# A change to a kernel

A Trainium2 kernel in raw Bass. Each change is traced through the code before it is run; then its result is given, and at the end why.

## The inputs

The reference program's inputs, by name, type and shape:

~~~text
x: float32 [8, 128, 128]
ctx_768: float32 [8, 128, 96]
mask_BxS_bf1: bool [8, 128]
mask_BxS2_bf1: bool [8, 128]
mask_BxS2_bk0: bool [8, 128]
L0_attn_Wq: float32 [128, 1024]
L0_attn_Wk: float32 [128, 1024]
L0_attn_Wv: float32 [128, 1024]
L0_attn_Wo: float32 [1024, 128]
L0_xattn_Wq: float32 [128, 512]
L0_xattn_Wk: float32 [96, 512]
L0_xattn_Wv: float32 [96, 512]
L0_xattn_Wout: float32 [512, 128]
L0_xattn_bout: float32 [128]
L0_ffn_router_w: float32 [8, 128]
L0_ffn_w1: float32 [8, 128, 512]
L0_ffn_b1: float32 [8, 512]
L0_ffn_w2: float32 [8, 512, 128]
L0_ffn_b2: float32 [8, 128]
L1_attn_Wq: float32 [16, 128, 64]
L1_attn_Wk: float32 [16, 128, 64]
L1_attn_Wv: float32 [16, 128, 64]
L1_attn_proj_w: float32 [128, 1024]
L1_attn_proj_b: float32 [128]
L1_xattn_Wq: float32 [128, 128]
L1_xattn_Wk: float32 [96, 128]
L1_xattn_Wv: float32 [96, 128]
L1_xattn_W_film_in: float32 [128, 256]
L1_xattn_b_film_in: float32 [256]
L1_xattn_W_film_out: float32 [128, 256]
L1_xattn_b_film_out: float32 [256]
L1_xattn_g_norm_in: float32 [128]
L1_xattn_b_norm_in: float32 [128]
L1_xattn_g_norm_out: float32 [128]
L1_xattn_b_norm_out: float32 [128]
L1_xattn_g_ffn: float32 [128]
L1_xattn_b_ffn: float32 [128]
L1_xattn_W1: float32 [128, 512]
L1_xattn_b1: float32 [512]
L1_xattn_W2: float32 [512, 128]
L1_xattn_b2: float32 [128]
L1_xattn_log_dt: float32 [128]
L1_xattn_A_re: float32 [128, 64]
L1_xattn_A_im: float32 [128, 64]
L1_xattn_C_re: float32 [128, 64]
L1_xattn_C_im: float32 [128, 64]
L1_xattn_D_skip: float32 [128]
L1_xattn_mod_gate: float32 []
L1_ffn_wqkv: float32 [2, 128, 1536]
L1_ffn_q_scale: float32 [2, 64]
L1_ffn_k_scale: float32 [2, 64]
L1_ffn_wo: float32 [2, 512, 128]
L1_ffn_ln_g: float32 [2, 128]
L1_ffn_ln_b: float32 [2, 128]
L1_ffn_w1: float32 [2, 128, 682]
L1_ffn_b1: float32 [2, 682]
L1_ffn_w2: float32 [2, 341, 128]
L1_ffn_b2: float32 [2, 128]
L2_attn_Wq: float32 [128, 128]
L2_attn_bq: float32 [128]
L2_attn_Wk: float32 [128, 128]
L2_attn_bk: float32 [128]
L2_attn_Wv: float32 [128, 128]
L2_attn_bv: float32 [128]
L2_attn_Wo: float32 [128, 128]
L2_attn_bo: float32 [128]
L2_attn_rel_k_emb: float32 [257, 8]
L2_attn_rel_v_emb: float32 [257, 8]
L2_xattn_Wq: float32 [128, 128]
L2_xattn_Wk: float32 [96, 128]
L2_xattn_Wv: float32 [96, 128]
L2_xattn_Wo: float32 [128, 128]
L2_ffn_gate_w: float32 [128, 8]
L2_ffn_w1: float32 [8, 128, 512]
L2_ffn_w2: float32 [8, 512, 128]
L3_attn_Wq_down: float32 [128, 1024]
L3_attn_Wk_down: float32 [128, 1024]
L3_attn_Wv_down: float32 [128, 1024]
L3_attn_Wq_up_c: float32 [64, 4]
L3_attn_Wq_up_e: float32 [64, 4]
L3_attn_Wk_up_c: float32 [64, 4]
L3_attn_Wk_up_e: float32 [64, 4]
L3_attn_Wv_up: float32 [64, 8]
L3_attn_Wc: float32 [128, 128]
L3_xattn_ln_x_g: float32 [96]
L3_xattn_ln_x_b: float32 [96]
L3_xattn_ln_l_g: float32 [128]
L3_xattn_ln_l_b: float32 [128]
L3_xattn_qn_g: float32 [64]
L3_xattn_kn_g: float32 [64]
L3_xattn_Wq: float32 [128, 128]
L3_xattn_Wkv: float32 [256, 96]
L3_xattn_Wlkv: float32 [256, 128]
L3_xattn_Wo: float32 [128, 128]
L3_xattn_bo: float32 [128]
L3_ffn_w_g: float32 [128, 8]
L3_ffn_c_fc: float32 [8, 128, 512]
L3_ffn_c_proj: float32 [8, 512, 128]
~~~

## The kernel

This version passes the check below. Parts that the changes do not touch are left out, as marked.

~~~python
import itertools
from contextlib import ExitStack
import numpy as np
import concourse.bass as bass
from concourse import mybir
LAYERS = (0, 1, 2, 3, 4, 5, 6, 7, 8, 9, 10, 11)
ALU = mybir.AluOpType
ACT = mybir.ActivationFunctionType
F32 = mybir.dt.float32
BF16 = mybir.dt.bfloat16
AX_X = mybir.AxisListType.X
ds = bass.ds
P = 128
B = 8
PAIRS = B // 2
D = 128
# ... lines 17 to 21 left out
    def __init__(self, sem, names, base=0):
        self.sem, self.names, self.now, self.base = sem, list(names), 0, base
        self.last_turn, self.left_out = None, []
        assert len(set(self.names)) == len(self.names)
    def leave_out(self, turn, names):
        self.last_turn, self.left_out = turn, [n for n in names if n in self.names]
# ... lines 28 to 42 left out
    def at(self, name, it=0):
        place = self.names.index(name)
        if isinstance(it, int) and it == self.last_turn:
            place -= sum(n in self.left_out for n in self.names[:place])
        return (it + 1) * len(self.names) + (self.base + place + 1)
class Core:
    def __init__(self, nc, ctx):
        self.nc, self.ctx, self.counts = nc, ctx, {}
        self.ln_sem = {n: self.sem(f"ln_{n}") for n in ("dve", "pool", "pe", "act")}
        self.tables_loaded = 0
        self.ln_passed = dict.fromkeys(self.ln_sem, 0)
    def sbuf(self, name, shape, dt=F32):
        return self.ctx.enter_context(self.nc.sbuf_tensor(name, shape, dt))
    def sem(self, name):
        return self.ctx.enter_context(self.nc.semaphore(name))
    def marks(self, name, names):
        return Marks(self.sem(name), names)
    def count(self, name):
        if name not in self.counts:
            self.counts[name] = Count(self.sem(name))
        self.counts[name].base = self.counts[name].raised
        return self.counts[name]
    def loop_marks(self, name, names, loops):
        count = self.count(name)
# ... lines 67 to 77 left out
        for _ in range(n):
# ... lines 79 to 81 left out
        for _ in range(n):
            self.nc.tensor.matmul(self.ps[bank][:, :], self.ident_bf[:, :], self.key_bias[:, 0:BANK], start=True, stop=True)
    def load_table(self, func):
        self.tables_loaded += 1
        place = self.tables_loaded % 8
        self.nc.scalar.activation(self.unused[:, place:place + 1], self.ones[:, 0:1], func)
# ... lines 88 to 92 left out
    def __init__(self, tensor):
        self.tensor, self.at = tensor, 0
    def take(self, *shape):
        n = int(np.prod(shape))
        ap = self.tensor[:, self.at:self.at + n]
        self.at += n
        assert self.at <= self.tensor.shape[1], self.at
        if len(shape) == 2:
            ap = ap.rearrange("p (a b) -> p a b", a=shape[0])
        if len(shape) == 3:
            ap = ap.rearrange("p (a b c) -> p a b c", a=shape[0], b=shape[1])
        return ap
def for_heads(bias, n=4):
    return bias.unsqueeze(1).broadcast_to([bias.shape[0], n, bias.shape[1]])
def layer_l0_xattn(core, tag, w):
    nc, ps, norm = core.nc, core.ps, NormInBlock(core, ready=2)
    next_norm = NormInBlock(core, earlier=norm)
    H, K = 8, 64
    CH = H * K // P
# ... lines 112 to 118 left out
    top, inv = c.take(2, CH), c.take(2, CH)
    o, oT = c.take(2, BANK), c.take(2 * CH, P).rearrange("p (r i) t -> p r i t", r=2)
    by_head = lambda ap: ap.rearrange("p (h k) -> p h k", k=P)
    rows = lambda n: slice(K * n, K * n + K)
    half = lambda h: slice(h * BANK, h * BANK + BANK)
    (ones_set, x_out, biased, filled, emptied, scores, tops, shifted, turned, exped, valued, inverse, normed, added) = (
        core.count(n) for n in (
            "ones_set", "x_out", "x_biased", "bank_filled", "bank_emptied", "attn_scores", "attn_tops", "attn_shifted",
            "attn_turned", "attn_exped", "attn_valued", "attn_inverse", "attn_normed", "attn_added"))
    TURNS = range(-1, B + 2)
    first = [("k", 0, 0), ("q", 0, 0), ("q", 0, 1)] + [("k", 0, i) for i in range(1, CH)]
# ... lines 130 to 307 left out
    def __init__(self, sem):
        self.sem, self.raised, self.base = sem, 0, 0
    def up(self, by=1):
        self.raised += by
        return by
    def at(self, n, by=1):
        return self.base + (n + 1) * by
class NormInBlock:
    EVENTS = ("stats", "aggr", "eps", "rstd", "xn", "turned")
    def __init__(self, core, src=None, out=None, earlier=None, ready=0, begun=0):
        self.begun, self.skipped = begun, begun + (earlier.skipped if earlier is not None else 0)
        self.core, self.nc, self.ready = core, core.nc, ready
        self.src, self.out = core.x if src is None else src, core.xn if out is None else out
        self.counts = [core.count(f"norm_{n}") for n in self.EVENTS] if earlier is None else earlier.counts
        self.stats, self.aggr, self.eps, self.rstd, self.xn, self.turned = self.counts
        behind = lambda n: 0 if earlier is None else earlier.past[n] + 2
        self.past = {n: behind(n) - (ready >= needed) for n, needed in zip(self.EVENTS, (1, 1, 1, 1, 2, 3))}
# ... lines 325 to 329 left out
    def half(self, count, h):
        return count.at(self.past_of(count) + h)
# ... lines 332 to 335 left out
        nc, core = self.nc, self.core
# ... lines 337 to 342 left out
        core, half = self.core, B // 2
# ... lines 344 to 346 left out
        core, half = self.core, B // 2
# ... lines 348 to 351 left out
        core, half = self.core, B // 2
# ... lines 353 to 358 left out
        core, nc, rows = self.core, self.nc, slice(B // 2 * h, B // 2 * (h + 1))
# ... lines 360 to 378 left out
    def pool(self, pool, h):
        core, half = self.core, B // 2
        if h == 0 and self.ready > 0:
            return
        pool.wait_ge(self.eps.sem, self.half(self.eps, h))
        rows = slice(half * h, half * h + half)
        self.nc.gpsimd.tensor_tensor(core.ln_rstd[:, rows], core.ln_ve[:, rows], core.ln_half[:, rows], ALU.pow) \
            .then_inc(self.rstd.sem, self.rstd.up())
# ... lines 387 to 393 left out
    STEPS = 2 * B
# ... lines 395 to 397 left out
    def __init__(self, core, c, wo, more=None, o=None):
        self.core, self.nc, self.wo = core, core.nc, wo
# ... lines 400 to 402 left out
        self.differed = core.count("differed")
        self.qT, self.km = c.take(B * P), c.take(4, B * P)
        self.vaug = c.take(B * 16, 9).rearrange("p (b h) d -> p b h d", h=16)
        self.shift, self.top = c.take(4, BANK), c.take(4, 4)
        self.prob = self.take_prob(c)
        m = more if more is not None else c
        self.oT, self.inv, self.o2 = m.take(BANK), self.take_inv(m), m.take(2, P)
# ... lines 410 to 481 left out
    def pe(self, pe, bias, before_scores, at_step, amid, early=()):
# ... lines 483 to 544 left out
    def dve(self, dve, amid, late, ahead, begin=False):
# ... lines 546 to 599 left out
    nc, ps, norm = core.nc, core.ps, NormInBlock(core, ready=1)
    ahead = NormInBlock(core, earlier=norm)
# ... lines 602 to 605 left out
    ones_set, keys_made, values_made, keys_out, keys_read, keys_out1, values_out, x_out, queries_made, queries_out = (
        core.count(n) for n in ("ones_set", "keys_made", "values_made", "keys_out", "keys_read",
                                                "keys_out1", "values_out", "x_out", "queries_made", "queries_out"))
    keys_dve = core.count("moved")
    half = lambda h: slice(h * BANK, h * BANK + BANK)
# ... lines 611 to 701 left out
    nc, ps, norm = core.nc, core.ps, NormInBlock(core, ready=1)
    ahead = NormTwice(core, core.xn, earlier=norm)
# ... lines 704 to 711 left out
    (ones_set, eff_made, eff_out, x_out, made, rotated, k_summed, q_summed, keys_out, values_made, values_out) = (
        core.count(n) for n in ("ones_set", "eff_made", "eff_out", "x_out", "made", "rotated",
                                                "k_summed", "q_summed", "keys_out", "values_made", "values_out"))
    keys_dve, keys_pool = core.count("moved"), core.count("keys_out1")
    half = lambda h: slice(h * BANK, h * BANK + BANK)
# ... lines 717 to 850 left out
class Link:
    def __init__(self, eng, chain):
        self.eng, self.chain, self.n = eng, chain, 0
    def __call__(self, *instructions):
        for ins in instructions:
            ins.then_inc(self.chain.sem, self.chain.up())
            self.n += 1
        self.eng.wait_ge(self.chain.sem, self.chain.at(self.n - 1))
# ... lines 859 to 862 left out
    def __init__(self, core, tag, c, w):
        self.core, self.nc, self.tag = core, core.nc, tag
        self.wr, self.tri = w.take(8), w.take(P)
        self.gates, self.val, self.prob = c.take(8, B), c.take(B, 8), c.take(B, 8)
        self.spare, self.top, self.col, self.total = c.take(B, 16), c.take(B, 8), c.take(B), c.take(B)
        self.picks, self.before = [c.take(B, 8) for _ in range(2)], [c.take(B, 8) for _ in range(2)]
        self.chain, self.scored, self.shifted, self.exped, self.picked, self.counted, self.done = (
            core.count(f"route_{n}") for n in ("chain", "logits", "shifted", "exp", "picks", "counts", "by_token"))
    def scores(self, n=0):
        at = 64 * n
# ... lines 873 to 893 left out
        link = Link(dve, self.chain)
# ... lines 895 to 905 left out
class RouteToPlaces(Route):
    CAP = int(2 * 1.25 * B * P // 8)
    CAP += CAP % 2
    FIRST, LAST = 2, 7
    TILES = -(-(LAST - FIRST) * CAP // P)
# ... lines 911 to 924 left out
        self.left, self.kept = [c.take(B, 16) for _ in range(2)], [c.take(B, 8) for _ in range(2)]
# ... lines 926 to 929 left out
    def pool(self, pool):
        self.nc.gpsimd.memset(self.lows, self.LOW).then_inc(self.cleared.sem, self.cleared.up())
        self.nc.gpsimd.memset(self.zeros, 0.0).then_inc(self.cleared.sem, self.cleared.up())
# ... lines 933 to 955 left out
        counts, kept, spots = self.by_batch(self.scores(k)), self.kept[k], self.spots[:, self.of(k), :]
        dve.wait_ge(self.counted.sem, self.counted.at(k))
        link(nc.vector.scalar_tensor_tensor(out=kept, in0=counts, scalar=self.CAP + 0.5, in1=self.picks[k],
                                            op0=ALU.is_lt, op1=ALU.mult))
# ... lines 960 to 965 left out
        nc, val, prob, kept = self.nc, self.val, self.prob, self.kept
        scores = self.by_batch(self.scores())
        link = self.link = Link(dve, self.chain)
# ... lines 969 to 988 left out
        nc, some, link = self.nc, slice(self.FIRST, self.LAST), self.link
# ... lines 990 to 994 left out
    at = width + 2 * BANK * e
    return buffer[:, at:at + BANK], buffer[:, at + BANK:at + 2 * BANK]
def mixture(core, tag, c, buffer, w1, w2, act_func, route, aside=None):
    nc, ps, x, norm = core.nc, core.ps, core.x, NormInBlock(core, ready=2, begun=3)
    other = None if aside is None else NormInBlock(core, aside, aside, earlier=norm)
    ahead = NormInBlock(core, earlier=norm if other is None else other)
# ... lines 1001 to 1006 left out
    half = lambda h: slice(h * BANK, h * BANK + BANK)
# ... lines 1008 to 1138 left out
def layer_l3_ffn(core, tag, w, w1, w2):
    nc, ps, x, norm = core.nc, core.ps, core.x, NormInBlock(core, out=core.rows[:, :, 0:D], ready=2, begun=2)
# ... lines 1141 to 1143 left out
    CAP, FIRST, LAST, TILES = route.CAP, route.FIRST, route.LAST, route.TILES
    dense = lambda experts: [(e, h) for e in experts for h in range(2)]
    jobs = dense(range(FIRST)) + [(LAST, 0)] + [(e, None) for e in range(FIRST, LAST)] + [(LAST, 1)]
    A, Z = 2 * FIRST + 1, 2 * FIRST + 1 + LAST - FIRST
# ... lines 1148 to 1159 left out
    half = lambda h: slice(h * BANK, h * BANK + BANK)
# ... lines 1161 to 1402 left out
def layer_l0_ffn(core, tag, w, w1, w2):
    nc, ps, norm = core.nc, core.ps, NormInBlock(core, ready=2, begun=3)
    E, HC = 8, 4
    CAP = int(P * 2.0 / E) + 1
# ... lines 1407 to 1417 left out
    own, left, top = c.take(P)[0:64, :], c.take(P)[0:64, :], c.take(8)[0:64, :]
# ... lines 1419 to 1604 left out
def layer_l0_attn(core, tag, w):
    nc, ps, norm = core.nc, core.ps, NormInBlock(core)
    ahead = NormInBlock(core, earlier=norm)
    CH, K = 8, 64
# ... lines 1609 to 1623 left out
    with nc.Block(tag, no_gpsimd_drain=True) as block:
# ... lines 1625 to 1702 left out
            def exps(b):
                for n in range(2):
                    act.wait_ge(tops.sem, tops.at(2 * b + n))
                    for i in range(4):
                        j = 4 * n + i
                        e = nc.scalar.activation(ek[:, j, :], ps[K_BANKS[n]][:, i * P:(i + 1) * P], ACT.Exp,
                                                 bias=top[:, b % 2, j:j + 1], accum_out=tot[:, b % 2, j:j + 1])
                    e.then_inc(exped.sem, exped.up())
# ... lines 1711 to 1731 left out
        def _(dve):
# ... lines 1733 to 1743 left out
            for s in range(B + 2):
# ... lines 1745 to 1762 left out
                if 0 <= s - 1 < B:
                    dve.wait_ge(inverse.sem, inverse.at(s - 1))
                    for n in range(2):
                        dve.wait_ge(heads_made.sem, heads_made.at(2 * (s - 1) + n))
                        nc.vector.tensor_tensor(gg[:, chunks(n), :], by_chunk(ps[G_BANKS[n]][:, :]),
                                                inv[:, (s - 1) % 2, chunks(n)].unsqueeze(2).broadcast_to([P, 4, P]),
                                                ALU.mult).then_inc(scaled.sem, scaled.up())
                if s < B:
                    dve.wait_ge(sums_made.sem, sums_made.at(2 * s))
                    nc.vector.tensor_copy(us[:, half(0)], ps[U_BANKS[0]][:, :]) \
# ... lines 1773 to 1804 stand in the diff
        return 2 * (self.TOP // 8 * (b - self.first) + r) + n
    def one_round(self, dve, b, r, free=None):
        nc, first_head = self.nc, b % self.SLOTS * self.H
        here = self.heads(b)
        src, top = (self.s[:, here], self.best0) if r == 0 else (self.left[:, here], self.best)
        for n in range(2):
            if r > 0:
                dve.wait_ge(self.removed.sem, self.removed.at(self.round_at(b, r - 1, n)))
# ... lines 1813 to 1822 left out
        if r == 0:
            nc.vector.tensor_reduce(self.nmax[:, b % self.SLOTS, :], self.best0[:, :, 0:1], AX_X, ALU.max, negate=True) \
                .then_inc(self.negated.sem, self.negated.up())
def layer_l1_attn(core, tag, w):
# ... lines 1827 to 1833 left out
    qT, kT = (c.take(2 * 16, P).rearrange("p (r s) t -> p r s t", r=2) for _ in range(2))
# ... lines 1835 to 1851 stand in the diff
    tokens = lambda ap: ap.rearrange("p (b t) -> p b t", b=2)
    rows = lambda n: slice(K * n, K * n + K)
# ... lines 1854 to 1860 stand in the diff
            "attn_shifted", "attn_valued", "attn_outs", "attn_added", "chained", "keys_made", "keys_out",
            "queries_made", "queries_out", "mean_out", "film_out", "attn_projected", "exped_left", "kept", "values_out", "inputs_ready", "differed"))
    taps = core.count("taps_stored")
    g_in, b_in = (Carve(core.beside_next.tensor[:, at:at + D]).take(D) for at in core.norm_in)
    inputs_at = core.scratch[:, D * P + 2 * B * D:D * P + 3 * B * D].rearrange("p (b d) -> p b d", b=B)
# ... lines 1866 to 1900 left out
    with nc.Block(tag, no_gpsimd_drain=True) as block:
# ... lines 1902 to 1918 left out
        def _(pool):
# ... lines 1920 to 1925 stand in the diff
                    pool.wait_ge(ahead.eps.sem, ahead.half(ahead.eps, 0))
                    nc.gpsimd.tensor_tensor(core.ln_rstd[:, 2:4], core.ln_ve[:, 2:4], core.ln_half[:, 2:4], ALU.pow) \
                        .then_inc(ahead.rstd.sem, ahead.rstd.up())
                if 0 <= n + 1 < STEPS:
                    for i in range(2):
                        part = prob[:, (n + 1) % 2, 4 * i:4 * i + 4, :]
                        pool.wait_ge(inverse.sem, inverse.at(2 * (n + 1) + i))
                        nc.gpsimd.tensor_tensor(part, part, inv[:, (n + 1) % 2, 4 * i:4 * i + 4].unsqueeze(2)
                                                .broadcast_to([P, 4, P]), ALU.mult).then_inc(scaled.sem, scaled.up())
                u = finished(n)
                if n == 5:
# ... lines 1937 to 1948 stand in the diff
                    nc.gpsimd.tensor_tensor(xs, xs, y, ALU.add).then_inc(added.sem, added.up())
# ... lines 1950 to 2116 left out
        def _(act):
# ... lines 2118 to 2129 left out
                a.then_inc(emptied.sem, emptied.up())
# ... lines 2131 to 2136 stand in the diff
                    act.wait_ge(cleared.sem, cleared.at(0))
                    for h in range(4):
                        part = slice(32 * h, 32 * h + 32)
                        a = nc.scalar.copy(by_own_head[part, :, h, :], src[part, 0:2 * P].rearrange("p (b k) -> p b k", b=2))
# ... lines 2141 to 2149 left out
            for n in TURNS:
                if 0 <= n + 1 < STEPS:
                    r = (n + 1) % 2
                    for i in range(2):
# ... lines 2154 to 2156 left out
                        for j in range(4):
                            a = nc.scalar.activation(prob[:, r, 4 * i + j, :], score_bank(n + 1, i)[:, j * P:(j + 1) * P],
                                                     ACT.Exp, bias=top[:, r, 4 * i + j:4 * i + j + 1],
                                                     accum_out=total[:, r, 4 * i + j:4 * i + j + 1])
# ... lines 2161 to 2176 stand in the diff
                        nc.scalar.activation(yT[:, :, rows(i)], tokens(bank("yT", u, i)[:, 0:P]), ACT.Identity, bias=bp) \
# ... lines 2178 to 2183 left out
                if n == STEPS - 1:
                    act.wait_ge(headed.sem, headed.at(1))
# ... lines 2186 to 2195 left out
                if u is not None:
                    src = bank("y", u)
                    if u > 0:
                        act.wait_ge(added.sem, added.at(u - 1))
# ... lines 2200 to 2205 stand in the diff
            dve.wait_ge(norm.turned.sem, norm.half(norm.turned, 1))
# ... lines 2207 to 2319 left out
    def __init__(self, core, out, earlier=None, ready=0):
        super().__init__(core, out=out, earlier=earlier, ready=ready)
        self.first, self.chained = core.count("norm_first"), core.count("chained")
# ... lines 2323 to 3122 left out
            def up(d, h, i):
                n, m = chunk_at(d, h, i), WIDTHS[i]
                if n >= 2:
                    pe.wait_ge(gated.sem, gated.at(n - 2))
                pe.wait_ge(taken.sem, taken.at(hand_at(d, (5, 8)[h])))
                for part in range(2):
                    mm = nc.tensor.matmul(ps[GATED_BANKS[h][i][part]][0:m, :],
                                          w1[d][:, part * HID + i * P:part * HID + i * P + m], xn2T[:, half(h)],
                                          start=True, stop=True)
                mm.then_inc(up_made.sem, up_made.up())
# ... lines 3133 to 3221 left out
            def take(d, n, bank):
                act.wait_ge(handed.sem, handed.at(hand_at(d, n)))
                if n > 0:
                    a = nc.scalar.activation(xn2T[:, (n - 1) * P:n * P], ps[bank][:, HF:HF + P], ACT.Identity,
                                             bias=lb[d], scale=lg[d])
                if n < B:
                    a = nc.scalar.copy(moved[:, n % 2, :], ps[bank][:, 0:HF])
                a.then_inc(taken.sem, taken.up())
# ... lines 3230 to 3589 left out
def top_attention(core, tag, c, spare, toe, wq, wk, wv, film, film_bias, gate, g_in, b_in, u, scale_out, shift_out):
# ... lines 3591 to 3605 stand in the diff
    (values_made, values_out, x_out, queries_made, queries_out, chained, inputs,
     scores, copied, exped, exped_left, kept, differed,
     mean_made, mean_out, text_made, text_out, film_made, film_out, modulated, rows, last_kept, last_steps) = (
# ... lines 3609 to 3614 left out
    LAST = B - 1
    SCORE_BANKS, MEAN_BANK, FILM_BANKS, LAST_FILM_BANKS = (0, 1, 2, 3), 4, (5, 6), (6, 7)
    VALUE_BANKS, TURN_BANK, QUERY_BANK = (4, 5), 6, 7
    mean_at, text_at = ps[MEAN_BANK][:, 0:P], ps[MEAN_BANK][:, P:2 * P]
    part_of = lambda a, n: a.rearrange("p (x n k) -> p x n k", x=2, k=P)[:, :, n, :]
    with nc.Block(tag, no_gpsimd_drain=True) as block:
# ... lines 3621 to 3628 left out
        @block.gpsimd
# ... lines 3630 to 3661 stand in the diff
                    pool.wait_ge(film_out.sem, film_out.at(4 * b + 1))
# ... lines 3663 to 3670 stand in the diff
                pe.wait_ge(copied.sem, copied.at(b - 1 - FIRST))
                if b == B // 2:
                    pe.wait_ge(queries_out.sem, queries_out.at(0))
                scores_of_best_keys(core, pe, b, qT, keys)
            def open_film(b):
                if b == 0:
                    pe.wait_ge(values_out.sem, values_out.at(1))
# ... lines 3678 to 3689 left out
            for b in range(B):
                m = nc.tensor.matmul(ps[VALUE_BANKS[b // 4]][:, b % 4 * P:(b % 4 + 1) * P], core.ctxT[0:CTX, b * P:(b + 1) * P],
# ... lines 3692 to 3720 stand in the diff
                nc.tensor.matmul(text_at, v[:, b, :], meanT, start=True, stop=True) \
                    .then_inc(text_made.sem, text_made.up())
                pe.wait_ge(text_out.sem, text_out.at(b))
                if b < LAST:
# ... lines 3725 to 3733 left out
        def _(act):
            act.wait_ge(*core.w_loaded["l1_xattn"])
            def take_film(b):
# ... lines 3737 to 3741 left out
                for n in range(1 if b == LAST else 2):
# ... lines 3743 to 3746 left out
                    nc.scalar.activation(shift, bank[:, at[1]], ACT.Copy, scale=gate) \
                        .then_inc(film_out.sem, film_out.up())
            def exps_left(b):
                if b > 1:
                    act.wait_ge(mean_made.sem, mean_made.at(b - 2))
                for h in range(H):
                    if h % 2 == 0 and b >= FIRST:
                        act.wait_ge(removed.sem, removed.at(search.round_at(b, TOP // 8 - 1, h // 2)))
                    a = nc.scalar.activation(e_left[b % 2][:, h, :], left[:, slot(b, h), :], ACT.Exp,
                                             bias=nmax[:, b % SLOTS, h:h + 1], accum_out=tot_left[:, b % 2, h:h + 1])
                a.then_inc(exped_left.sem, exped_left.up())
# ... lines 3758 to 3765 stand in the diff
                a.then_inc(exped.sem, exped.up())
# ... lines 3767 to 3774 stand in the diff
                               core.banks[:, 0:H * BANK].rearrange("p (h k) -> p h k", k=BANK)[:, :, 0:P]) \
                    .then_inc(copied.sem, copied.up())
            def take_mean(b):
                act.wait_ge(mean_made.sem, mean_made.at(b))
                nc.scalar.copy(meanT, mean_at).then_inc(mean_out.sem, mean_out.up())
            def take_text(b):
                act.wait_ge(text_made.sem, text_made.at(b))
                nc.scalar.copy(ctT, text_at).then_inc(text_out.sem, text_out.up())
            copy_scores(FIRST)
            for n in range(2):
# ... lines 3785 to 3812 stand in the diff
            for t in range(FIRST, B):
# ... lines 3814 to 3826 stand in the diff
                 nc.vector.tensor_tensor(last, e[LAST % 2], last, ALU.subtract))
            nc.vector.tensor_tensor(last, last, last_weight.unsqueeze(2).broadcast_to([P, H, P]), ALU.mult) \
                .then_inc(last_kept.sem, last_kept.up())
            dve.wait_ge(film_out.sem, film_out.at(4 * LAST))
            step(nc.vector.tensor_tensor(u[:, LAST, :], u[:, LAST, :], film_in[:, 0, :], ALU.mult))
            dve.wait_ge(film_out.sem, film_out.at(4 * LAST + 1))
            nc.vector.tensor_tensor(u[:, LAST, :], u[:, LAST, :], film_in[:, 1, :], ALU.add) \
                .then_inc(last_kept.sem, last_kept.up())
def state_space_out(core, tag, c, toe, u, gate, scale_out, shift_out, w1, w2, b1, b2, gf, bf, g_out, b_out):
# ... lines 3836 to 3839 left out
    turns, parts, g_kept = c.take(2 * 4, P), c.take(B, 2, 6), c.take(D)
    following = NormInBlock(core, out=core.scratch[:, 0:B * D].rearrange("p (b d) -> p b d", d=D), earlier=mid)
    hT = [toe[:, 16 * n:16 * n + 16, :].rearrange("p (i a) t -> p i (a t)", i=HC) for n in range(2)]
    half = lambda h: slice(h * BANK, h * BANK + BANK)
    in_half = lambda h: slice(B // 2 * h, B // 2 * (h + 1))
    every = lambda a: a.unsqueeze(1).broadcast_to([P, B // 2, D])
    (film_taken, convolved, copied, turned, modulated, shifted, measured, biased, x_biased, x_out, up, gelu, down) = (
# ... lines 3847 to 3852 stand in the diff
        @block.tensor
        def _(pe):
# ... lines 3855 to 3857 left out
            pe.wait_ge(core.counts["last_kept"].sem, core.counts["last_kept"].at(1))
# ... lines 3859 to 3907 left out
        def _(act):
            for n, (out, shape, bias) in enumerate(((scale_out, ACT.Identity, core.ones[:, 0:1]), (shift_out, ACT.Copy, 0.0))):
                nc.scalar.activation(out[:, B - 1, :], ps[7][:, n * P:(n + 1) * P], shape, scale=gate,
                                     bias=bias).then_inc(film_taken.sem, film_taken.up())
            for g in range(GROUPS):
                act.wait_ge(convolved.sem, convolved.at(g))
                if g >= 2:
# ... lines 3915 to 3920 stand in the diff
                    .then_inc(x_out.sem, x_out.up())
            def take_gelu(h, i):
                act.wait_ge(up.sem, up.at(HC * h + i))
                nc.scalar.activation(hT[h][:, i, :], ps[i][:, :], ACT.Gelu, bias=b1[:, i:i + 1]) \
# ... lines 3925 to 3933 left out
            core.load_table(ACT.Exp)
            act.wait_ge(up.sem, up.at(HC - 1))
            act.wait_ge(following.turned.sem, following.half(following.turned, 0))
# ... lines 3937 to 3950 stand in the diff
                    .then_inc(shifted.sem, shifted.up())
# ... lines 3952 to 4006 left out
    def __init__(self, core, u, banks, g_out, g_kept, down, biased, x_biased):
        self.core, self.nc = core, core.nc
        self.banks = banks
        self.u, self.g_out, self.g_kept = u, g_out, g_kept
        self.down, self.biased, self.x_biased = down, biased, x_biased
        self.summed, self.counted, self.joined, self.eps, self.rooted, self.centred, self.added = (
            core.count(n) for n in ("rows_summed", "q_summed", "k_summed", "made_squared", "norm_first",
                                    "attn_differed", "rows_weighed"))
# ... lines 4015 to 4170 left out
def build(nc, x_in, ctx_in, ctxk_in, masks_in, text_in, ssm_in, out, weights, experts):
    names = [LAYER_NAMES[n] for n in LAYERS]
    with ExitStack() as ctx:
# ... lines 4174 to 4199 left out
        core.banks = ctx.enter_context(nc.psum_tensor("bank", [P, 8 * BANK], F32))
# ... lines 4201 to 4329 left out
~~~

## The check

Each version is built for the chip and then run in the instruction-level simulator with its race detector on. The run must end, and the outputs must be finite and agree with the reference within bounds. A version can fail by a data race, a semaphore race, a deadlock, NaN or inf, wrong values, a read of memory that it has not written, or a refusal by the build. The simulator fills memory that was never written with NaN and refuses most reads of bytes that still belong to an earlier tile.

## Change 1, to the kernel above

~~~diff
--- before.py
+++ after.py
@@ -1773,32 +1773,41 @@
                         .then_inc(sums_dve.sem, sums_dve.up())
                 if s == 2:
                     core.take_masks(dve)
-def begin_inputs(core, link, pool, search, u, g_in, b_in, h):
+def begin_roots(core, link, search, h):
     rows = slice(B // 2 * h, B // 2 * (h + 1))
-    var, rstd, part = search.var[:, rows], search.rstd[:, rows], u[:, rows, :]
-    every = lambda a: a.unsqueeze(1).broadcast_to([P, B // 2, D])
+    var, rstd = search.var[:, rows], search.rstd[:, rows]
     tt, ts = core.nc.gpsimd.tensor_tensor, core.nc.gpsimd.tensor_scalar
     link(tt(var, core.ln_mv[:, rows, 1], core.ln_rstd[:, rows], ALU.mult))
     link(tt(var, var, core.ln_rstd[:, rows], ALU.mult))
     link(ts(var, var, 1e-5, None, ALU.add))
     link(tt(rstd, var, core.ln_half[:, rows], ALU.pow))
+def begin_inputs(core, link, search, u, g_in, b_in, h):
+    rows = slice(B // 2 * h, B // 2 * (h + 1))
+    rstd, part = search.rstd[:, rows], u[:, rows, :]
+    every = lambda a: a.unsqueeze(1).broadcast_to([P, B // 2, D])
+    tt = core.nc.gpsimd.tensor_tensor
     link(tt(part, core.xn[:, rows, :], rstd.unsqueeze(2).broadcast_to([P, B // 2, D]), ALU.mult))
     link(tt(part, part, every(g_in), ALU.mult))
     link(tt(part, part, every(b_in), ALU.add))
 class BestKeys:
     H, TOP, SLOTS = 4, 32, 3
-    def __init__(self, core, c, spare, first):
+    def __init__(self, core, spare, first):
         self.core, self.nc, self.first = core, core.nc, first
         H, SLOTS = self.H, self.SLOTS
         self.s, self.nmax = spare.take(SLOTS * H, P), spare.take(SLOTS, H)
-        self.best0, self.best = c.take(H, 8), c.take(H, 8)
+        self.best0, self.best = spare.take(H, 8), spare.take(H, 8)
+        self.minus_one, self.weight = spare.take(H), spare.take(H)
         self.e0, self.tot, self.tot_left = spare.take(H, P), spare.take(2, H), spare.take(2, H)
         self.var, self.rstd = spare.take(B), spare.take(B)
         kept = Carve(core.scratch)
-        kept.at = SCRATCH - (SLOTS + 1) * H * P
-        assert c.at <= kept.at
-        self.e_left0, self.left = kept.take(H, P), kept.take(SLOTS * H, P)
+        kept.at = self.start = SCRATCH - (SLOTS + 3) * H * P
+        self.e1, self.e_left1, self.e_left0, self.left = (kept.take(n * H, P) for n in (1, 1, 1, SLOTS))
         self.tops, self.removed, self.negated = (core.count(n) for n in ("values_made", "removed", "negated"))
+    def pool_weight(self, link, b):
+        nc, weight = self.nc, self.weight
+        link(nc.gpsimd.tensor_tensor(weight, self.tot[:, b % 2, :], self.tot_left[:, b % 2, :], ALU.subtract))
+        link(nc.gpsimd.tensor_tensor(weight, weight, self.minus_one, ALU.pow))
+        link(nc.gpsimd.tensor_scalar(weight, weight, self.core.text_on[:, b:b + 1], 1.0 / self.H, ALU.mult, ALU.mult))
     def heads(self, b):
         return slice(b % self.SLOTS * self.H, b % self.SLOTS * self.H + self.H)
     def round_at(self, b, r, n):
@@ -1835,17 +1844,18 @@
     vtok = c.take(2, H * K)
     values = c.take(4 * 16, K).rearrange("p (r s) d -> p r s d", r=4)
     prob, probT = c.take(2 * 8, P).rearrange("p (r s) k -> p r s k", r=2), c.take(2, BANK)
-    top, total, inv = (c.take(2, 8) for _ in range(3))
     oT = c.take(2 * H, P).rearrange("p (r h) t -> p r h t", r=2)
     yT, y = c.take(2, P), c.take(2, D)
-    rest = c.take(4 * P)
     following = Carve(core.beside_next.tensor)
     wq_next, wk_next = following.take(P), following.take(P)
     following.at = 7 * P
     film_bias = following.take(4 * P)
     following.at = core.width["l1_xattn"]
     keys_next, queries_next = following.take(B * P), following.take(B * P)
-    search = BestKeys(core, c, following, 0)
+    search = BestKeys(core, following, 0)
+    top, total, inv = (following.take(2, 8) for _ in range(3))
+    assert c.at <= search.start
+    rest = search.e1.rearrange("p h k -> p (h k)")
     by_own_head = w.take(2 * 4, P).rearrange("p (b h) k -> p b h k", b=2)
     by_head = lambda ap: ap.rearrange("p (h k) -> p h k", k=P)
     by_bank = lambda ap: ap.rearrange("p h k -> p (h k)")
@@ -1854,7 +1864,7 @@
     half = lambda h: slice(h * BANK, h * BANK + BANK)
     (x_out, filled, emptied, emptied_dve, stored, loaded0, loaded1, scores, tops, exped, inverse, scaled, turned,
      copied, valued, outs, added, chained, keys_made, keys_out, queries_made, queries_out, first_eps, first_rstd, cleared,
-     third_exped, third_left, third_copied, headed, begun) = (
+     best_exped, best_left, third_copied, headed, begun) = (
         core.count(n) for n in (
             "x_out", "bank_filled", "bank_emptied", "attn_back", "v_stored", "v_loaded0", "v_loaded1",
             "attn_scores", "attn_tops", "attn_exped", "attn_inverse", "attn_normed", "attn_turned",
@@ -1920,6 +1930,7 @@
             for h in range(2):
                 norm.pool(pool, h)
             link = Link(pool, begun)
+            link(nc.gpsimd.memset(search.minus_one, -1.0))
             nc.gpsimd.memset(by_own_head.rearrange("p b h k -> p (b h k)"), 0.0).then_inc(cleared.sem, cleared.up())
             for n in TURNS:
                 if n == 10:
@@ -1937,12 +1948,22 @@
                     pool.wait_ge(first_eps.sem, first_eps.at(0))
                     nc.gpsimd.tensor_tensor(core.ln_rstd[:, 0:2], core.ln_ve[:, 0:2], core.ln_half[:, 0:2], ALU.pow) \
                         .then_inc(first_rstd.sem, first_rstd.up())
+                if n == STEPS - 2:
+                    pool.wait_ge(ahead.rstd.sem, ahead.half(ahead.rstd, 0))
+                    begin_roots(core, link, search, 0)
                 if n == STEPS - 1:
                     pool.wait_ge(*core.w_loaded["l1_xattn"])
-                    pool.wait_ge(ahead.rstd.sem, ahead.half(ahead.rstd, 0))
                     pool.wait_ge(ahead.xn.sem, ahead.batch(ahead.xn, 3))
                     pool.wait_ge(filled.sem, filled.at(place["yT", 2, 1]))
-                    begin_inputs(core, link, pool, search, inputs_at, g_in, b_in, 0)
+                    begin_inputs(core, link, search, inputs_at, g_in, b_in, 0)
+                    pool.wait_ge(best_left.sem, best_left.at(0))
+                    link(nc.gpsimd.tensor_tensor(search.e_left0, search.e0, search.e_left0, ALU.subtract))
+                    search.pool_weight(link, 0)
+                    link(nc.gpsimd.tensor_tensor(search.e_left0, search.e_left0,
+                                                 search.weight.unsqueeze(2).broadcast_to([P, 4, P]), ALU.mult))
+                if n == STEPS:
+                    pool.wait_ge(best_left.sem, best_left.at(1))
+                    link(nc.gpsimd.tensor_tensor(search.e_left1, search.e1, search.e_left1, ALU.subtract))
                 if u is not None:
                     pool.wait_ge(*emptied_by["y", u])
                     xs = core.x[:, 2 * u:2 * u + 2, :]
@@ -2131,6 +2152,18 @@
             def next_keys():
                 act.wait_ge(keys_made.sem, keys_made.at(1))
                 nc.scalar.copy(keys_next[:, half(1)], ps[S_BANKS[1]][:, :]).then_inc(keys_out.sem, keys_out.up())
+            def best_exps(b, e):
+                act.wait_ge(search.negated.sem, search.negated.at(b))
+                for h in range(4):
+                    a = nc.scalar.activation(e[:, h, :], search.s[:, 4 * b + h, :], ACT.Exp, bias=search.nmax[:, b, h:h + 1],
+                                             accum_out=search.tot[:, b, h:h + 1])
+                a.then_inc(best_exped.sem, best_exped.up())
+            def best_exps_left(b, e_left):
+                act.wait_ge(search.removed.sem, search.removed.at(search.round_at(b, 3, 1)))
+                for h in range(4):
+                    a = nc.scalar.activation(e_left[:, h, :], search.left[:, 4 * b + h, :], ACT.Exp,
+                                             bias=search.nmax[:, b, h:h + 1], accum_out=search.tot_left[:, b, h:h + 1])
+                a.then_inc(best_left.sem, best_left.up())
             def empty_ahead(kind, b=0):
                 if kind == "keys":
                     src = bank("keys")
@@ -2161,16 +2194,10 @@
                         a.then_inc(exped.sem, exped.up())
                 if n == STEPS:
                     next_keys()
-                    act.wait_ge(search.negated.sem, search.negated.at(0))
-                    for h in range(4):
-                        a = nc.scalar.activation(search.e0[:, h, :], search.s[:, h, :], ACT.Exp, bias=search.nmax[:, 0, h:h + 1],
-                                                 accum_out=search.tot[:, 0, h:h + 1])
-                    a.then_inc(third_exped.sem, third_exped.up())
-                    act.wait_ge(search.removed.sem, search.removed.at(search.round_at(0, 3, 1)))
-                    for h in range(4):
-                        a = nc.scalar.activation(search.e_left0[:, h, :], search.left[:, h, :], ACT.Exp,
-                                                 bias=search.nmax[:, 0, h:h + 1], accum_out=search.tot_left[:, 0, h:h + 1])
-                    a.then_inc(third_left.sem, third_left.up())
+                    best_exps(1, search.e1)
+                    best_exps_left(1, search.e_left1)
+                if n == STEPS - 2:
+                    best_exps(0, search.e0)
                 u = finished(n)
                 if u is not None:
                     for i in range(2):
@@ -2200,6 +2227,8 @@
                     nc.scalar.copy(y.rearrange("p b d -> p (b d)"), src[:, 0:2 * D]).then_inc(emptied.sem, emptied.up())
                 if n in AHEAD_LAST:
                     empty_ahead(*AHEAD_LAST[n])
+                if n == STEPS - 2:
+                    best_exps_left(0, search.e_left0)
         @block.vector
         def _(dve):
             norm.dve(dve)
@@ -3591,15 +3620,16 @@
     nc, ps, norm = core.nc, core.ps, NormInBlock(core, ready=3, begun=2)
     H, K, TOP = 4, 32, 32
     keys, qT, v = spare.take(B * P), spare.take(B * P), c.take(B, P)
-    search = BestKeys(core, c, spare, 3)
+    search = BestKeys(core, spare, 3)
     s, left, nmax, removed, negated = search.s, search.left, search.nmax, search.removed, search.negated
     SLOTS, FIRST = search.SLOTS, search.first
     slot = lambda b, h: b % SLOTS * H + h
-    e, e_left = [search.e0, c.take(H, P)], [search.e_left0, c.take(H, P)]
-    tot, tot_left, weight = search.tot, search.tot_left, c.take(H)
+    e, e_left = [search.e0, search.e1], [search.e_left0, search.e_left1]
+    tot, tot_left, weight = search.tot, search.tot_left, search.weight
     meanT, ctT = c.take(P), c.take(P)
     film_in = spare.take(2, P)
-    minus_one, last_weight = c.take(H), c.take(H)
+    last_weight = c.take(H)
+    assert c.at <= search.start
     half = lambda h: slice(h * BANK, h * BANK + BANK)
     in_half = lambda h: slice(B // 2 * h, B // 2 * (h + 1))
     every = lambda a: a.unsqueeze(1).broadcast_to([P, B // 2, D])
@@ -3630,32 +3660,28 @@
         def _(pool):
             pool.wait_ge(*core.w_loaded["l1_xattn"])
             link = Link(pool, chained)
-            link(nc.gpsimd.memset(minus_one, -1.0))
-            def weigh(b):
-                if b > 0:
-                    pool.wait_ge(kept.sem, kept.at(b - 1))
-                link(nc.gpsimd.tensor_tensor(weight, tot[:, b % 2, :], tot_left[:, b % 2, :], ALU.subtract))
-                link(nc.gpsimd.tensor_tensor(weight, weight, minus_one, ALU.pow))
-                link(nc.gpsimd.tensor_scalar(weight, weight, core.text_on[:, b:b + 1], 1.0 / H, ALU.mult, ALU.mult))
+            norm.pool(pool, 1)
             for t in range(1, B + 2):
-                if t == 1:
-                    norm.pool(pool, 1)
-                if t == 3:
+                if t == 2:
                     norm.wait_xn(pool, B - 1)
                     pool.wait_ge(norm.rstd.sem, norm.half(norm.rstd, 1))
-                    begin_inputs(core, link, pool, search, u, g_in, b_in, 1)
-                if t - 1 < LAST:
-                    left_out = e_left[(t - 1) % 2]
+                    begin_roots(core, link, search, 1)
+                    begin_inputs(core, link, search, u, g_in, b_in, 1)
+                if t < LAST:
+                    left_out = e_left[t % 2]
                     if t > 1:
                         pool.wait_ge(exped.sem, exped.at(t - 2))
                         pool.wait_ge(exped_left.sem, exped_left.at(t - 2))
-                    nc.gpsimd.tensor_tensor(left_out, e[(t - 1) % 2], left_out, ALU.subtract).then_inc(differed.sem, differed.up())
-                    weigh(t - 1)
-                    pool.wait_ge(differed.sem, differed.at(t - 1))
+                        nc.gpsimd.tensor_tensor(left_out, e[t % 2], left_out, ALU.subtract) \
+                            .then_inc(differed.sem, differed.up())
+                        pool.wait_ge(kept.sem, kept.at(t - 2))
+                    search.pool_weight(link, t)
+                    if t > 1:
+                        pool.wait_ge(differed.sem, differed.at(t - 2))
                     nc.gpsimd.tensor_tensor(left_out, left_out, weight.unsqueeze(2).broadcast_to([P, H, P]), ALU.mult) \
                         .then_inc(kept.sem, kept.up())
-                if 0 <= t - 3 < LAST:
-                    b = t - 3
+                if 0 <= t - 2 < LAST:
+                    b = t - 2
                     pool.wait_ge(film_out.sem, film_out.at(4 * b))
                     nc.gpsimd.tensor_tensor(u[:, b, :], u[:, b, :], film_in[:, 0, :], ALU.mult) \
                         .then_inc(inputs.sem, inputs.up())
@@ -3663,8 +3689,6 @@
                     pool.wait_ge(inputs.sem, inputs.at(b))
                     nc.gpsimd.tensor_tensor(u[:, b, :], u[:, b, :], film_in[:, 1, :], ALU.add) \
                         .then_inc(modulated.sem, modulated.up())
-                    pool.wait_ge(film_out.sem, film_out.at(4 * b + 3))
-                    nc.gpsimd.tensor_tensor(shift_out[:, b, :], shift_out[:, b, :], core.xn[:, b, :], ALU.add)
         @block.tensor
         def _(pe):
             def score(b):
@@ -3692,29 +3716,32 @@
                                      wv[0:CTX, :], start=True, stop=True)
                 if b % 4 == 3:
                     m.then_inc(values_made.sem, values_made.up())
+            def mean(b):
+                if b == 0:
+                    pe.wait_ge(values_out.sem, values_out.at(0))
+                elif b < LAST:
+                    pe.wait_ge(kept.sem, kept.at(b - 1))
+                else:
+                    pe.wait_ge(last_kept.sem, last_kept.at(0))
+                if b > 0:
+                    pe.wait_ge(text_out.sem, text_out.at(b - 1))
+                for h in range(H):
+                    m = nc.tensor.matmul(mean_at, e_left[b % 2][:, h, :], core.ident[:, :],
+                                         start=(h == 0), stop=(h == H - 1), is_transpose=True)
+                m.then_inc(mean_made.sem, mean_made.up())
+            mean(0)
             norm.pe(pe, 1, TURN_BANK)
             pe.wait_ge(x_out.sem, x_out.at(0))
             nc.tensor.matmul(ps[QUERY_BANK][:, :], wq, core.xnT[:, half(1)], start=True, stop=True) \
                 .then_inc(queries_made.sem, queries_made.up())
             score(4)
-            for t in range(2, B + 2):
-                b = t - 2
+            for b in range(B):
                 open_film(b)
-                if b < LAST:
-                    pe.wait_ge(kept.sem, kept.at(b))
-                else:
-                    pe.wait_ge(last_kept.sem, last_kept.at(0))
                 if b > 0:
-                    pe.wait_ge(text_out.sem, text_out.at(b - 1))
-                else:
-                    pe.wait_ge(values_out.sem, values_out.at(0))
-                for h in range(H):
-                    m = nc.tensor.matmul(mean_at, e_left[b % 2][:, h, :], core.ident[:, :],
-                                         start=(h == 0), stop=(h == H - 1), is_transpose=True)
-                m.then_inc(mean_made.sem, mean_made.up())
-                if t + 3 < B:
-                    score(t + 3)
-                if t == LAST:
+                    mean(b)
+                if b > 0 and b + 4 < B:
+                    score(b + 4)
+                if b == 5:
                     pe.wait_ge(copied.sem, copied.at(LAST - FIRST))
                     core.keep_clock_bf(SCORE_BANKS[3], 3)
                 pe.wait_ge(mean_out.sem, mean_out.at(b))
@@ -3758,8 +3785,10 @@
             def exps(b):
                 if b >= FIRST:
                     act.wait_ge(negated.sem, negated.at(b - FIRST))
-                if b > 1:
-                    act.wait_ge(differed.sem, differed.at(b - 2))
+                if b == 3:
+                    act.wait_ge(kept.sem, kept.at(0))
+                if b > 3:
+                    act.wait_ge(differed.sem, differed.at(b - 4))
                 for h in range(H):
                     a = nc.scalar.activation(e[b % 2][:, h, :], s[:, slot(b, h), :], ACT.Exp,
                                              bias=nmax[:, b % SLOTS, h:h + 1], accum_out=tot[:, b % 2, h:h + 1])
@@ -3767,8 +3796,8 @@
             def copy_scores(b):
                 if b > FIRST:
                     act.wait_ge(scores.sem, scores.at(b - FIRST - 1))
-                if b > SLOTS:
-                    act.wait_ge(exped.sem, exped.at(b - SLOTS - 1))
+                if b > SLOTS + 1:
+                    act.wait_ge(exped.sem, exped.at(b - SLOTS - 2))
                 if b >= FIRST + SLOTS:
                     act.wait_ge(removed.sem, removed.at(search.round_at(b - SLOTS, 0, 1)))
                 nc.scalar.copy(s[:, search.heads(b), :],
@@ -3785,28 +3814,28 @@
                 act.wait_ge(values_made.sem, values_made.at(n))
                 nc.scalar.copy(v[:, in_half(n), :].rearrange("p b d -> p (b d)"), ps[VALUE_BANKS[n]][:, :]) \
                     .then_inc(values_out.sem, values_out.up())
-            exps(1)
+            take_mean(0)
+            exps(2)
             act.wait_ge(norm.turned.sem, norm.half(norm.turned, 1))
             nc.scalar.copy(core.xnT[:, half(1)], ps[TURN_BANK][:, :]).then_inc(x_out.sem, x_out.up())
-            exps_left(1)
+            exps_left(2)
             act.wait_ge(queries_made.sem, queries_made.at(0))
             nc.scalar.mul(qT[:, half(1)], ps[QUERY_BANK][:, :], K ** -0.5).then_inc(queries_out.sem, queries_out.up())
             copy_scores(FIRST + 1)
-            for t in range(2, B + 3):
-                if FIRST <= t <= B:
-                    exps_left(t - 1)
-                if t - 2 < B:
-                    take_mean(t - 2)
-                if t < B:
-                    exps(t)
-                if t + 3 < B:
-                    copy_scores(t + 3)
-                if 0 <= t - 2 < B:
-                    take_text(t - 2)
-                if 0 <= t - 3 < B:
-                    take_film(t - 3)
-                if t == B:
-                    core.load_table(ACT.Gelu)
+            take_text(0)
+            exps(3)
+            for b in range(1, B):
+                take_mean(b)
+                if b + 4 < B:
+                    copy_scores(b + 4)
+                if b == 1:
+                    take_film(0)
+                take_text(b)
+                if FIRST <= b + 1 < B:
+                    exps_left(b + 1)
+                if FIRST < b + 2 < B:
+                    exps(b + 2)
+                take_film(b)
         @block.vector
         def _(dve):
             norm.dve_stats(dve, 1)
@@ -3814,13 +3843,13 @@
                 for r in range(TOP // 8):
                     if r == 0:
                         dve.wait_ge(copied.sem, copied.at(t - FIRST))
-                    free = (exped_left.sem, exped_left.at(t - SLOTS - 1)) if r == 0 and t > SLOTS else None
+                    free = (exped_left.sem, exped_left.at(t - SLOTS - 2)) if r == 0 and t > SLOTS + 1 else None
                     search.one_round(dve, t, r, free)
                     if t == FIRST and r == 0:
                         norm.dve_xn(dve, 1)
             step, last = Link(dve, last_steps), e_left[LAST % 2]
-            dve.wait_ge(exped.sem, exped.at(LAST - 1))
-            dve.wait_ge(exped_left.sem, exped_left.at(LAST - 1))
+            dve.wait_ge(exped.sem, exped.at(LAST - 2))
+            dve.wait_ge(exped_left.sem, exped_left.at(LAST - 2))
             step(nc.vector.tensor_tensor(last_weight, tot[:, LAST % 2, :], tot_left[:, LAST % 2, :], ALU.subtract))
             step(nc.vector.reciprocal(last_weight, last_weight))
             step(nc.vector.tensor_scalar(last_weight, last_weight, core.text_on[:, LAST:B], 1.0 / H, ALU.mult, ALU.mult),
@@ -3847,6 +3876,7 @@
         core.count(n) for n in (
             "mean_out", "attn_scores", "qk_out", "attn_turned", "attn_tops", "attn_shifted", "squared", "differed", "x_biased",
             "x_out", "attn_projected", "attn_exped", "attn_valued"))
+    chained = core.count("chained")
     tail = SumTail(core, u, DOWN_BANK, g_out, g_kept, down, biased, x_biased)
     core.begun_l1_ffn = following, tail
     with nc.Block(tag, no_gpsimd_drain=True) as block:
@@ -3915,6 +3945,7 @@
                     act.wait_ge(turned.sem, turned.at(g - 2))
                 nc.scalar.copy(turns[:, g % 2 * 4:g % 2 * 4 + 4, ::-1],
                                ps[g % 4][:, :].rearrange("p (i t) -> p i t", t=P)).then_inc(copied.sem, copied.up())
+            core.load_table(ACT.Gelu)
             def take_x(h):
                 act.wait_ge(mid.turned.sem, mid.half(mid.turned, h))
                 nc.scalar.activation(core.xnT[:, half(h)], ps[6 + h][:, :], ACT.Identity, bias=bf, scale=gf) \
@@ -3937,14 +3968,20 @@
             nc.scalar.copy(core.xnT[0:D // 2, half(0)], ps[6][0:D // 2, :])
         @block.gpsimd
         def _(pool):
-            pool.wait_ge(film_taken.sem, film_taken.at(1))
-            nc.gpsimd.tensor_tensor(shift_out[:, B - 1, :], shift_out[:, B - 1, :], core.xn[:, B - 1, :], ALU.add)
+            link = Link(pool, chained)
             for h in range(2):
-                nc.gpsimd.tensor_tensor(core.x[:, in_half(h), :], core.x[:, in_half(h), :], every(b_out), ALU.add) \
-                    .then_inc(x_biased.sem, x_biased.up())
-            nc.gpsimd.tensor_copy(g_kept, g_out)
-            pool.wait_ge(x_biased.sem, x_biased.at(1))
+                if h == 1:
+                    pool.wait_ge(film_taken.sem, film_taken.at(1))
+                link(nc.gpsimd.tensor_tensor(shift_out[:, in_half(h), :], shift_out[:, in_half(h), :], core.xn[:, in_half(h), :],
+                                             ALU.add))
             for g in range(GROUPS - 1):
+                if g in (1, 3):
+                    h = g // 2
+                    nc.gpsimd.tensor_tensor(core.x[:, in_half(h), :], core.x[:, in_half(h), :], every(b_out), ALU.add) \
+                        .then_inc(x_biased.sem, x_biased.up())
+                if g == 5:
+                    link(nc.gpsimd.tensor_copy(g_kept, g_out))
+                    pool.wait_ge(x_biased.sem, x_biased.at(1))
                 pool.wait_ge(modulated.sem, modulated.at(g))
                 some = slice(16 * g, 16 * g + 16)
                 nc.gpsimd.tensor_tensor(y[:, :, some], y[:, :, some], shift_out[:, :, some], ALU.add) \
~~~

### Trace

1. Hunks in order.
- `begin_roots` is split from `begin_inputs`. `BestKeys` moves `best0`, `best`, `minus_one`, `weight` into `spare`, adds `e1`, `e_left1` at `SCRATCH - 6*512`, and gains `pool_weight`.
- `l1_attn` carve: `top, total, inv` follow `search` in `beside_next`; `rest` aliases `e1`; new assert.
- Counts renamed `best_exped`, `best_left`.
- Pool: linked memset of `minus_one`; roots at `STEPS-2`; batch 0 weighed at `STEPS-1`; batch 1 subtracted at `STEPS`.
- Act: exps of batch 0 at `STEPS-2`, batch 1 at `STEPS`.
- `top_attention` carve uses the `search` buffers.
- Its pool loop shifts one batch and loses the `shift_out += xn` add with its `film_out.at(4b+3)` wait.
- PE: `mean(0)` hoisted (bank 4); loop over `b`.
- Act and DVE: `exped`, `exped_left`, `differed`, `kept` indices; new act order; Gelu load removed.
- `state_space_out`: `chained` link, Gelu load, the `shift_out` add, later `x_biased` and `g_kept`.

2. Do both layers name the same bytes? `l1_attn` takes `keys_next, queries_next`, then `BestKeys`; `top_attention` takes `keys, qT`, then `BestKeys`. The takes match, so `minus_one` is read where the memset wrote it. `film_in` lies over `top, total, inv`, which belong to the earlier block. `spare` grows by 72 floats. `SCRATCH` and the buffer width are left out, so the asserts cannot be summed. All new pool operands are SBUF.

3. Pool in `l1_attn`. `begin_roots` reads `ln_rstd[:, 0:4]` after `pool.wait_ge(ahead.rstd.sem, ahead.half(ahead.rstd, 0))`. Columns 0:2 come from the `n == 5` pool instruction, which is now ahead of the `ahead.xn` wait. The Trainium skill, GPSIMD Engine Reference, states that an instruction completes only when all eight cores are done; each core takes instructions in order, so completion of the `n == 10` write implies the earlier one. At `STEPS-1` pool reads `e0`, `e_left0`, `tot[:,0]`, `tot_left[:,0]` after `best_left.at(0)`. Act issues `best_exps(0)` before `best_exps_left(0)` on its FIFO queue, and the increment rides on the last activation. The same holds for batch 1 with `best_left.at(1)`. Every pool step is linked, so pool has waited for each write before the block ends.

4. Can the earlier act waits hang? Act now needs `removed.at(round_at(0,3,1))` at `STEPS-2` and `round_at(1,3,1)` at `STEPS`. The DVE schedule of `l1_attn` is left out. The last users of `rest`, which `best_exps(1, search.e1)` overwrites, are left out too. Both stay open.

5. Increment order in `top_attention` (B=8, LAST=7, FIRST=SLOTS=3).
- `exps`: 2, 3, then `3 < b+2 < 8` gives 4..7. Batch k is `exped.at(k-2)`.
- `exps_left`: 2, then 3..7. Batch k is `exped_left.at(k-2)`.
- `kept`: t=1..6, batch k is `at(k-1)`. `differed`: t=2..6, batch k is `at(k-2)`.
Against these: pool t=2 waits `exped.at(0)`, t=6 `at(4)`, its own batch. `mean(1)` waits `kept.at(0)`, `mean(6)` `kept.at(5)`. DVE waits `at(5)`, batch 7, the sixth increment. `copy_scores(5)` waits `exped.at(0)`, batch 2, the holder of slot 2; `copy_scores(7)` waits `at(2)`, batch 4, slot 1. `free` at t=5 is `exped_left.at(0)`, batch 2; at t=7 `at(2)`, batch 4. For t=3 and 4 the slot's readers ran in the earlier block. Every index lands on the intended batch.

6. Is `tot` overwritten under `pool_weight`? `exps(4)` waits `differed.at(0)`, but `pool_weight(link, 2)` reads `tot[:,0]` after that increment. On act, `exps(4)` stands in trip b=2 behind `take_mean(2)`, which waits `mean_made.at(2)`; `mean(2)` waited `kept.at(1)`, raised after the linked weight steps of batch 2. The same chain covers `exps(7)` in trip b=5 through `kept.at(4)`. `exps(3)` stands before `take_mean(1)` and has its own line: `if b == 3: act.wait_ge(kept.sem, kept.at(0))`. `exps(2)` overwrites what pool read in the earlier block. `exps_left(k)` waits `mean_made.at(k-2)`, which frees `e_left[k%2]` and `tot_left`. `weight` is rewritten at t>1 only after `kept.at(t-2)`.

7. PSUM. `mean(0)` writes bank 4, also `VALUE_BANKS[0]`, after `values_out.at(0)`. `mean_at` and `text_at` share bank 4: `mean(b)` waits `text_out.at(b-1)` and the text matmul waits `mean_out.at(b)`, so PE and act alternate. Scores remain 4, then 5, 6, 7 at b=1..3, each behind `copied.at(b-1-FIRST)`. `keep_clock_bf` at `b == 5` is the old `t == 7`. `meanT` is rewritten after `take_text(b-1)` has seen `text_made`.

8. Cycles in `top_attention`.
- `take_mean(0)` needs only `values_out.at(0)`, issued just before.
- Pool runs `norm.pool(pool, 1)` and t=1 without act, so `kept.at(0)` arrives for `exps(3)` and `mean(1)`. `negated.at(0)` needs `copy_scores(3)` only.
- PE issues `open_film(1)` before `mean(1)`, while act takes film 0 after `take_mean(1)`. A wait there on film 0 would hang. The body is left out; the old loop ran `take_mean(1)` before `take_film(0)` at t=3 against the same PE order and ended, so no such wait exists.
- Pool t=2 needs DVE's `xn`, `exps(2)`, `exps_left(2)`, then `film_out.at(0)` and `at(1)` from `take_film(0)` in trip b=1. None of these needs pool past t=1.
- `film_in` for batch b is free after `modulated` of b-1, at t=b+1. That trip needs `exps_left(b+1)`, which act issues before `take_film(b)`. For b=2: `exps_left(3)` needs `mean_made.at(1)` and DVE's rounds of batch 3, both earlier.
- Last trips: `modulated` of batch 6 comes at t=8, inside `range(1, 10)`; `mean(7)` waits `last_kept.at(0)`, which needs `exps(7)` (b=5) and `exps_left(7)` (b=6).
No printed wait points forward at itself.

9. `state_space_out`. Rows 0..6 of `shift_out` were written by act in the previous block; row 7 is written here, and h=1 waits `film_taken.at(1)`. Each row gets `xn` once, as before (0..6 in the removed line, 7 here). The links finish both adds before `y += shift_out` at g=0. `x_biased` is raised at g=1 (h=0) and g=3 (h=1), and awaited at g=5. Slices of 16 over D=128 point to eight groups, so g reaches 6; `GROUPS` itself is left out. The definition of `mid`, any other user of `chained` in this block, and the next writer of `xn` or `g_out` are left out. `load_table` is removed once and added once, so `place` keeps its sequence.

10. Weighing. The printed lines give no certain fault: the shifted indices agree (step 5), and reuse and cycles close (steps 6 to 8). Possible faults rest on unseen lines, in the order met: a carve assert at build, a hang on the earlier `removed` waits, a race on `rest`/`e1`. The riskiest visible access is `exps(3)` overwriting `tot[:,1]` and `e1` while pool weighs batch 1, closed by `act.wait_ge(kept.sem, kept.at(0))`. The version is expected to pass.

Verdict before the run: it passes the check (chance of passing: 64 in 100).

### Result

The version passed the check.

## Why change 1 passed

A near version failed with a data race:

~~~text
RaceCondition: Single-core race (core 0)
WRITE(weights0) without proper synchronization with prior op READ(weights0) which is Pool instruction #258, but this WRITE is only synchronized with Pool instructions through #257.
Prior Instruction I-4753 :  PL TensorTensor out=[dt.float32@weights0_set+6743:[[7680, 128], [1, 4]]] in=[dt.float32@weights0_set+7263:[[7680, 128], [1, 4]], dt.float32@weights0_set+7271:[[7680, 128], [1, 4]]] op=AluOpType.subtract  update:S[chained]++1
[cut]
~~~

From that version to this one:

~~~diff
--- before.py
+++ after.py
@@ -3786,4 +3786,6 @@
                 if b >= FIRST:
                     act.wait_ge(negated.sem, negated.at(b - FIRST))
+                if b == 3:
+                    act.wait_ge(kept.sem, kept.at(0))
                 if b > 3:
                     act.wait_ge(differed.sem, differed.at(b - 4))
~~~

The weakest place is `exps(3)` in `top_attention`. Its `accum_out` overwrites `tot[:, 1, :]`, which `search.pool_weight(link, t)` reads at t=1. Before the change, `take_mean(1)` stood ahead of `exps(3)` and carried pool's `kept` through PE. Now `exps(3)` comes first, and the `differed` wait starts at `b > 3`. The order rests on `if b == 3: act.wait_ge(kept.sem, kept.at(0))`. Pool raises `kept` on the multiply that follows the three linked weight steps of batch 1.

The near version lacks that wait. Its message names I-4753, a Pool subtract over 4 elements that raises `chained`: the first line of `pool_weight`. The offsets fix the slot. `weight` is at 6743; its 4 floats and the 512 of `e0` put `tot` at 7259 and `tot_left` at 7267. So 7263 and 7271 are slot 1 of each. The writer is cut from the message; it is likely the first activation of `exps(3)`. That write is synchronized only through Pool #257, likely the `norm.pool(pool, 1)` instruction, one short of the read at #258.

The rule, from the message and from the Trainium skill, "Trainium Architecture — The Big Picture": engines run in parallel and only semaphores order them, so a write over bytes that another engine reads must be ordered after that read through semaphores, for instance by a wait on a later compute instruction of that engine, as with `kept` here. Neither version was run on a chip.

The trace in hindsight. Step 6 decided it: it saw `exps(3)` ahead of `take_mean(1)` and named its `kept.at(0)` wait. Step 5's indices recount correctly.

Step 3, "Every pool step is linked", is false: only the added steps and those of `begin_roots` and `begin_inputs` are; the `by_own_head` memset raises `cleared` and the `xs` add raises `added`. Step 3 also misplaces "now ahead of the `ahead.xn` wait": the `n == 5` instruction stood there before, and what moved ahead of that wait is `begin_roots`. Step 10 wrongly adds "and `e1`" to the risk: pool at t=1 does not read `e1`; its subtract ran in `l1_attn`.

Steps 2, 4 and 9, and step 8 on `open_film` and `take_film`, rested on left-out lines. The build settles the carve asserts; the run settles the earlier `removed` waits and the `rest`/`e1` alias in the simulator only.

To carry over. When a pipeline is shifted by a batch and its first trips are pulled out ahead of the loop, check each hoisted writer of a two-slot buffer, `accum_out` targets included, for a wait that covers the other engine's last read of that slot. The order that the loop gave through a neighbouring wait may no longer stand in front of it.
